# Output projection moved to split bf16 operands, weight low-half subtraction gathered on one engine, and layer-norm start-up regrouped

A Trainium2 kernel in raw Bass, reviewed for correctness before it was run.

## The reference

~~~python
import numpy as np
import jax
import jax.numpy as jnp
def _softmax(x, axis=-1):
    return jax.nn.softmax(x, axis=axis)
def _gelu(x):
    return jax.nn.gelu(x, approximate=True)
def _silu(x):
    return jax.nn.silu(x)
def _sigmoid(x):
    return jax.nn.sigmoid(x)
def _layernorm(x, axis=-1, eps=1e-05):
    m = jnp.mean(x, axis=axis, keepdims=True)
    v = jnp.var(x, axis=axis, keepdims=True)
    return (x - m) / jnp.sqrt(v + eps)
def _scatter_add(tgt, idx, src, axis=0):
    return tgt.at[idx].add(src)
def _segment_sum(src, seg, n):
    return jax.ops.segment_sum(src, seg, n)
kernel_name = 'mk_prb_d1_jaxref_r4_607e33'
def setup_inputs(seed: int=0):
    np.random.seed(seed)
    _w = jnp.asarray
    def _L0_attn_setup():
        import jax, jax.numpy as jnp
        import numpy as np
        EMBED_DIM = 256
        NUM_HEADS = 16
        HEAD_DIM = EMBED_DIM // NUM_HEADS
        SCALING = HEAD_DIM ** (-0.5)
        key = jax.random.key(seed)
        k1, k2, k3, k4, k5 = jax.random.split(key, 5)
        B, S, E, H = (2, 512, EMBED_DIM, NUM_HEADS)
        x = jax.random.normal(k1, (B, S, E), dtype=jnp.float32)
        W_A = jax.random.normal(k2, (H, E), dtype=jnp.float32) * E ** (-0.5)
        W_V = jax.random.normal(k3, (E, E), dtype=jnp.float32) * E ** (-0.5)
        W_O = jax.random.normal(k4, (E, E), dtype=jnp.float32) * E ** (-0.5)
        b_O = jax.random.normal(k5, (E,), dtype=jnp.float32) * 0.01
        return {'x': x, 'W_A': W_A, 'W_V': W_V, 'W_O': W_O, 'b_O': b_O}
    _L0_attn_in = _L0_attn_setup()
    def _L0_ffn_setup():
        import jax, jax.numpy as jnp
        import numpy as np
        B, S, D, E, K = (4, 512, 256, 8, 2)
        H = 4 * D
        key = jax.random.key(seed)
        k0, k1, k2, k3 = jax.random.split(key, 4)
        x = jax.random.normal(k0, (B, S, D), dtype=jnp.float32)
        router_w = jax.random.normal(k1, (E, D), dtype=jnp.float32) * 0.02
        w1 = jax.random.normal(k2, (E, H, D), dtype=jnp.float32) * 0.02
        w2 = jax.random.normal(k3, (E, D, H), dtype=jnp.float32) * 0.02
        return {'x': x, 'router_w': router_w, 'w1': w1, 'w2': w2}
    _L0_ffn_in = _L0_ffn_setup()
    _d = {'L0_attn_x': _L0_attn_in['x'], 'L0_attn_W_A': _L0_attn_in['W_A'], 'L0_attn_W_V': _L0_attn_in['W_V'], 'L0_attn_W_O': _L0_attn_in['W_O'], 'L0_attn_b_O': _L0_attn_in['b_O'], 'L0_ffn_router_w': _L0_ffn_in['router_w'], 'L0_ffn_w1': _L0_ffn_in['w1'], 'L0_ffn_w2': _L0_ffn_in['w2']}
    _x0 = _d['L0_attn_x']
    _d['L0_attn_x'] = jax.random.normal(jax.random.fold_in(jax.random.key(seed), 1), (4, 1024, 256), dtype=_x0.dtype)
    del _x0
    return _d
def reference(L0_attn_x, L0_attn_W_A, L0_attn_W_V, L0_attn_W_O, L0_attn_b_O, L0_ffn_router_w, L0_ffn_w1, L0_ffn_w2):
    def _L0_attn_ref(x, W_A, W_V, W_O, b_O):
        import jax, jax.numpy as jnp
        import numpy as np
        EMBED_DIM = 256
        NUM_HEADS = 16
        HEAD_DIM = EMBED_DIM // NUM_HEADS
        SCALING = HEAD_DIM ** (-0.5)
        B, S, E = x.shape
        H, D = (NUM_HEADS, HEAD_DIM)
        z = jnp.einsum('bse,he->bsh', x, W_A) * SCALING
        z = jax.nn.softmax(z, axis=1)
        zp = jnp.transpose(z, (0, 2, 1))
        i = jnp.arange(S)[:, None]
        j = jnp.arange(S)[None, :]
        idx = (i - j) % S
        tril = (j <= i).astype(x.dtype)
        roll = zp[:, :, idx] * tril
        v = jnp.einsum('bse,fe->bsf', x, W_V).reshape(B, S, H, D)
        out = jnp.einsum('bhij,bjhd->bihd', roll, v).reshape(B, S, E)
        return jnp.einsum('bse,fe->bsf', out, W_O) + b_O
    def _L0_ffn_ref(x, router_w, w1, w2):
        import jax, jax.numpy as jnp
        import numpy as np
        B, S, D, E, K = (4, 512, 256, 8, 2)
        H = 4 * D
        b, s, d = x.shape
        e = router_w.shape[0]
        logits = jnp.einsum('bsd,ed->bse', x, router_w)
        probs = jax.nn.softmax(logits, axis=-1)
        topk_vals, topk_idx = jax.lax.top_k(probs, K)
        x_flat = x.reshape(b * s, d)
        vals = topk_vals.reshape(b * s, K)
        idx = topk_idx.reshape(b * s, K)
        out = jnp.zeros_like(x_flat)
        for eid in range(e):
            w = jnp.sum(jnp.where(idx == eid, vals, jnp.zeros((), x.dtype)), axis=-1)
            h = jax.nn.gelu(x_flat @ w1[eid].T, approximate=False)
            y = h @ w2[eid].T
            out = out + w[:, None] * y
        return out.reshape(b, s, d)
    x = L0_attn_x
    xn = _layernorm(x, axis=-1)
    x = x + _L0_attn_ref(xn, L0_attn_W_A, L0_attn_W_V, L0_attn_W_O, L0_attn_b_O) + _L0_ffn_ref(xn, L0_ffn_router_w, L0_ffn_w1, L0_ffn_w2)
    return x
_drawn_inputs = setup_inputs
def setup_inputs(seed=0):
    import zlib
    import numpy as np
    out = dict(_drawn_inputs(seed))
    spreads = {}
    factors = {'L0_attn_W_A': 2.862, 'L0_attn_b_O': 5.825}
    for name, (base, spread) in spreads.items():
        noise = np.random.default_rng([zlib.crc32(name.encode()), seed]).standard_normal(out[name].shape)
        drawn = base * np.exp(spread * noise) if base else spread * noise
        out[name] = jnp.asarray(drawn.astype(out[name].dtype))
    for name, factor in factors.items():
        out[name] = (out[name] * factor).astype(out[name].dtype)
    return out
~~~

## The kernel before

This version passed the check below.

Parts that the change does not touch are left out, as marked.

~~~python
from contextlib import ExitStack
import concourse.bass as bass
from concourse import mybir
F32 = mybir.dt.float32
BF16 = mybir.dt.bfloat16
I32 = mybir.dt.int32
U32 = mybir.dt.uint32
ALU = mybir.AluOpType
ACT = mybir.ActivationFunctionType
AX = mybir.AxisListType
P = 128
B, S, D = 4, 1024, 256
NH, HD = 16, 16
NE, H = 8, 1024
TOK = B * S
NT = TOK // P
NJ = S // P
KD = D // P
KH = H // P
NP = NE + NH + D
TS = 256
NTILE = (2 * TOK) // TS + NE - 1
NCOL = NTILE * TS // P
ROW = D + NE
PADROWS = 2 * P
NZ = S + P
HG = NH // NJ
NU = B * NJ
LEAD = 3
SH = 6
MAYBE = NU + NJ - SH
LN = ((0, 4), (4, 8), (8, 16), (16, 24), (24, 32))
NPS = 4
LATE0 = 24
PIECE = 1024
NPIECE = NE * 2 * KD * H // PIECE
NSTG = 4
ON_POOL = NPIECE - 2
NB_E = 8
SCALE = float(HD) ** -0.5
EPS = 1e-5
C_ID, C_P, C_EW, C_S, C_PAD = 0, 128, 129, 137, 137 + NTILE
C_F = C_PAD + NCOL
C_UT, C_ONE, C_IR, C_IA = 0, 128, 256, 384
C_B = C_IA + NCOL
def build(nc, x, routerT, waT, wvT, woT, b_o, w1T, w2T, const_f, const_b, zeros, out):
    x_b = x.rearrange("(b t p) d -> b p t d", p=P, t=NJ)
# ... lines 48 to 52 left out
    with ExitStack() as ctx:
        xn_dram = nc.dram_tensor("xn_table", [TOK + PADROWS, ROW], F32).ap()
        z_dram = nc.dram_tensor("z_reversed", [B, NJ, HG, 2, NZ], BF16).ap()
        v_dram = nc.dram_tensor("v_halves", [B, P, 2 * NH * NJ * HD], BF16).ap()
# ... lines 57 to 59 left out
        def sb(name, shape, dt, zone=None):
# ... lines 61 to 66 left out
            return t
        w1s = sb("w1s", [P, NE, 2, KD, H], BF16)
        w2_at = cursor[0]
        w2s = sb("w2s", [P, NE, KH, 2 * D], BF16)
# ... lines 71 to 87 left out
        ohr = nc.alloc_sbuf_tensor_at("onehot_r", [P, 2 * NB_E, P], BF16, offset=zone[0])
        xnT = sb("xnT", [P, 2, KD, P], F32, zone)
        wcat = sb("w_cat", [P, KD, NP], F32, zone)
        lg = sb("logits", [P, NT, NE + NH], F32, zone)
        prob = sb("prob", [P, NT, NE], F32, zone)
# ... lines 93 to 110 left out
        y = sb("y", [P, 2, D], F32, zone)
        bo = sb("b_o", [P, D], F32, zone)
        assert zone[0] >= z_end
        xs = sb("x_sorted", [P, 2, 2, ROW], F32, zone)
        xT = sb("xT_split", [P, 2, KD, TS], BF16, zone)
        act = sb("gelu", [P, 2, 2 * TS], F32, zone)
        gh = sb("gelu_hi", [P, KH, TS], BF16, zone)
        gl = sb("gelu_lo", [P, KH, TS], BF16, zone)
        wo = sb("w_o", [P, KD, D], F32, zone)
        cursor[0] = max(front_end, zone[0])
        aoT = sb("attn_outT", [P, KD, P], F32)
        cf = sb("const_f", [P, C_F], F32)
        cb = sb("const_b", [P, C_B], BF16)
        st = sb("stats", [P, NJ, 6], F32)
        mv = sb("mean_var", [P, NT, 2], F32)
        std = sb("std", [P, NT], F32)
        rstd = sb("rstd", [P, NT], F32)
        zst = sb("z_stats", [NH, 4], F32)
        eps = sb("eps", [P, 1], F32)
        colA = sb("place_col", [P, 2 * NT], F32)
        colR = sb("place_row", [P, 2 * NT], F32)
        e8 = sb("per_expert", [P, 6, NE], F32)
        e8i = sb("per_expert_i", [P, 2, NE], I32)
        teoh = sb("tile_onehot", [P, NTILE, NE], F32)
        tef = sb("tile_expert_f", [P, NTILE], F32)
        tei = sb("tile_expert", [P, NTILE + 1], I32)
        idt = sb("list", [P, NCOL], U32)
        idxs = sb("gather_index", [P, 4, 2], U32)
        g8 = sb("gate8", [P, 2, NE], F32)
# ... lines 140 to 142 left out
        bank = [ctx.enter_context(nc.psum_tensor(f"bank{i}", [P, 512], F32)) for i in range(4)]
        psz = ctx.enter_context(nc.psum_tensor("bank45", [P, 2, 512], F32))
        bank6 = ctx.enter_context(nc.psum_tensor("bank6", [P, 512], F32))
        bank7 = ctx.enter_context(nc.psum_tensor("bank7", [P, 512], F32))
# ... lines 147 to 153 left out
        ps_x = bank6
        ps_ot, ps_o = bank7[:, 0:D], bank7[:, D:2 * D]
        ident = cf[:, C_ID:C_ID + P]
        def sems(text):
            return [ctx.enter_context(nc.semaphore(n)) for n in text.split()]
        const_in, w_in, wo_in, pads_out, x_out, xn_out, z_out, w8_out = sems(
            "const_in w_in wo_in pads_out x_out xn_out z_out w8_out")
        x_in = sems("x_in0 x_in1 x_in2 x_in3 x_in0b")
        stage_in = sems("stage_in0 stage_in1 stage_in2 stage_in3")
        T_in = sems("T_in0 T_in1")
        g_in = sems("g_in0 g_in1")
        v_out = sems("v_out1 v_out2 v_out3")
        v_in, acc_out = sems("v_in acc_out")
        eps_done, zpad_done, held_done, stats_done, aggr_done, std_done, rstd_done, xn_done = sems(
            "eps_done zpad_done held_done stats_done aggr_done std_done rstd_done xn_done")
        tp_done, xnT_done, proj_done, lg_done, vhi_done, post_done, whi_done, wlo_done, wlast_done = sems(
            "tp_done xnT_done proj_done lg_done vhi_done post_done whi_done wlo_done wlast_done")
        ztp_done, zmax_done, zneg_done, zexp_done, zrec_done, zhi_done, zsplit_done = sems(
            "ztp_done zmax_done zneg_done zexp_done zrec_done zhi_done zsplit_done")
        route, route_exp, rsub_done, mask_done, gates_done, cnt_done, oneh_done, first_done, tile_part, row_part, listmm_done, list_done = sems(
            "route route_exp rsub_done mask_done gates_done cnt_done oneh_done first_done tile_part row_part listmm_done list_done")
        idx_done, xtp_done, xhi_done, xlo_done, g1_done, gelu_done, glo_done, g2_done, ylo_done, y_done = sems(
            "idx_done xtp_done xhi_done xlo_done g1_done gelu_done glo_done g2_done ylo_done y_done")
        g8_done, gate_done, conv_done, aoevac_done, aocur_done, aotp_done, aoT_done, wo_done, at_done = sems(
            "g8_done gate_done conv_done aoevac_done aocur_done aotp_done aoT_done wo_done at_done")
        V_SLOT = (0, 1, 2, 1)
        def w_piece(c):
            m, e, f = c // (NPIECE // 2), c % (NPIECE // 2) // 2, c % 2
            s = stage[:, c % NSTG, :]
            if m == 0:
                return w1s[:, e, 0, f], w1s[:, e, 1, f], s, w1_v[e, f]
            half = w2s[:, e, f * KH // 2:(f + 1) * KH // 2]
            return half[:, :, 0:D], half[:, :, D:2 * D], s.rearrange("p (c d) -> p c d", d=D), w2_v[e, f]
        def piece_at(t):
# ... lines 188 to 192 left out
        def for_tiles(eng, run):
            def units(n, b, j):
                conv = (b, j + SH) if j + SH < NJ else (b + 1, j + SH - NJ)
                proj = (conv[0] - 1, conv[1])
                if isinstance(n, int):
                    conv, proj = conv if n + SH < NU else None, proj if 0 <= n + SH - NJ < NU else None
                run(n, b, j, conv, proj)
            for n in range(NJ):
                units(n, 0, n)
# ... lines 202 to 212 left out
        def _(sp):
# ... lines 214 to 231 left out
            def v_write(b):
                sp.wait_ge(post_done, NJ * (b + 1))
                sp.dma_start(v_dram[b], vb[V_SLOT[b]][:, :, :, :, :].rearrange("p l h j d -> p (l h j d)")
                             ).then_inc(v_out[b - 1], 16)
            rows_out(0)
            for b in range(B):
                if b + 1 < B:
                    rows_out(b + 1)
                if b >= 1:
                    z_write(b - 1)
                    if b == 1:
                        v_write(b)
            sp.wait_ge(whi_done, NPIECE - 2)
            v_write(2)
            v_write(3)
            sp.wait_ge(gates_done, 1)
            sp.dma_start(xn_w8[:, :, D:ROW], t8[:, :, :]).then_inc(w8_out, 16)
            def toeplitz(u, b, j):
                src = z_dram[b, j]
                src = bass.AP(src.tensor, src.offset, [[1, P], [NZ, HG * 2], [1, S]])
                sp.dma_start(tz[:, j % 2].rearrange("p h l s -> p (h l) s"), src).then_inc(T_in[j % 2], 16)
            def reload(b, j, last):
                sp.wait_ge(conv_done, NJ * b + j + 1)
                if j + 2 < NJ:
                    toeplitz(NJ * b + j + 2, b, j + 2)
                elif not last:
                    toeplitz(NJ * b + j + 2, b + 1, j + 2 - NJ)
                if j == NJ - 1 and not last:
                    sp.dma_start(vb[0][:, :, :, :, :].rearrange("p l h j d -> p (l h j d)"),
                                 v_dram[b + 1]).then_inc(v_in, 16)
            sp.wait_ge(wlo_done, ON_POOL)
            sp.wait_ge(wlast_done, NPIECE - ON_POOL)
            sp.wait_ge(z_out, 16 * (B - 1))
            toeplitz(0, 0, 0)
            toeplitz(1, 0, 1)
            for j in range(SH - 1):
                reload(0, j, False)
            z_write(B - 1)
            for b in range(B - 1):
                sp.wait_ge(v_out[b], 16)
            sp.wait_ge(list_done, 1)
            sp.wait_ge(z_out, 16 * B)
            sp.dma_start(wo[:, :, :], woT.rearrange("(k p) n -> p k n", p=P)).then_inc(wo_in, 16)
            sp.dma_start(bo[:, :], b_o.partition_broadcast(P)).then_inc(wo_in, 16)
            for b in range(B):
                sp.dma_start(out_b[b], x_cp[b]).then_inc(x_out, 16)
            for j in range(SH - 1, NJ):
                reload(0, j, False)
            with sp.Fori(1, B - 1) as b:
                for j in range(NJ):
                    reload(b, j, False)
            for j in range(NJ - 2):
                reload(B - 1, j, True)
        @block.gpsimd
        def _(pool):
            nc.gpsimd.memset(held[:, :], 0.0).then_inc(held_done, 1)
            nc.gpsimd.memset(zhl[:, :, S:NZ], 0.0).then_inc(zpad_done, 1)
            for c in range(ON_POOL):
                hi, lo, s, _src = w_piece(c)
                pool.wait_ge(whi_done, c + 1)
                nc.gpsimd.tensor_tensor(lo, s, hi, ALU.subtract).then_inc(wlo_done, 1)
            def hold(i, n):
                if not isinstance(n, int):
                    nc.gpsimd.tensor_tensor(held[:, i:i + 1], held[:, 4:5], held[:, 4:5], ALU.add)
            def gather(n, s, si):
                nc.gpsimd.tensor_copy(idxs[:, si, :], idt[:, bass.ds(2 * n, 2)]).then_inc(idx_done, 1)
                pool.wait_ge(idx_done, n + 1)
                hold(0, n)
                for m in range(2):
# ... lines 301 to 303 left out
                    ).then_inc(g_in[s], 16)
            def tile(n, b, j, conv, proj):
                before = acc_before(n, b, j)
                if not isinstance(n, int) or n + 2 < NTILE:
                    pool.wait_ge(gate_done, n + 1)
                    pool.wait_ge(xtp_done, n + 1)
                    gather(n + 2, j % 2, (j + 2) % 4)
                for m in range(2):
# ... lines 312 to 320 left out
                    ).then_inc(acc_out, 16)
                if proj and j % 2 == 1:
                    add_rows(*proj, before + 2)
                if isinstance(n, int) and n >= MAYBE - 1:
                    pool.wait_ge(acc_out, 16 * acc_before(n + 1, 0, 0))
            def add_rows(b, j, before):
                pool.wait_ge(at_done, NJ * b + j + 1)
                pool.wait_ge(acc_out, 16 * before)
                hold(3, b)
# ... lines 330 to 350 left out
        def _(a):
            def load_piece(c):
                if c >= NSTG:
                    a.wait_ge(wlo_done, c - NSTG + 1)
                _hi, _lo, s, src = w_piece(c)
                a.dma_start(s, src).then_inc(
                    stage_in[c % NSTG], 16)
            def split_hi(c):
                hi, _lo, s, _src = w_piece(c)
                a.wait_ge(stage_in[c % NSTG], 16 * (c // NSTG + 1))
                nc.scalar.activation(hi, s, ACT.Copy).then_inc(whi_done, 1)
            def std_of(g):
                lo, hi = LN[g]
                a.wait_ge(aggr_done, hi)
                nc.scalar.activation(std[:, lo:hi], mv[:, lo:hi, 1], ACT.Sqrt,
                                     bias=eps[:, :]).then_inc(std_done, 1)
            def turned_in(t):
                a.wait_ge(tp_done, t + 1)
                if t >= 2:
                    a.wait_ge(proj_done, t - 1)
                nc.scalar.activation(xnT[:, t % 2].rearrange("p k n -> p (k n)"), ps_t[t % 2][:, 0:D],
                                     ACT.Copy).then_inc(xnT_done, 1)
            def z_exp(b):
                a.wait_ge(zneg_done, b + 1)
# ... lines 375 to 379 left out
            def z_hi(b):
                a.wait_ge(zrec_done, b + 1)
                if b >= 1:
                    a.wait_ge(z_out, 16 * b)
                nc.scalar.activation(zhl[:, 0, 0:S], ez[:, :], ACT.Copy,
                                     scale=zst[:, 3:4]).then_inc(zhi_done, 1)
            def evacuate(n, b, j):
                a.wait_ge(conv_done, n + 1)
                if j == 0 and not (isinstance(b, int) and b == 0):
                    a.wait_ge(aocur_done, b)
                dst = ao_acc[:, :, HG * HD * j:HG * HD * (j + 1)].rearrange("p i (h d) -> p h i d", h=HG)
                nc.scalar.activation(dst, ps_c.rearrange("p (h i d) -> p h i d", h=HG, d=HD),
                                     ACT.Copy).then_inc(aoevac_done, 1)
            a.wait_ge(eps_done, 1)
            a.wait_ge(x_in[4], 16)
            for c in range(NSTG - 1):
                load_piece(c)
            std_of(0)
            turned_in(0)
            std_of(1)
            for t in range(NT):
                b, j = t // NJ, t % NJ
                if t + 1 < NT:
                    turned_in(t + 1)
                c = piece_at(t)
                if c is not None:
                    split_hi(c)
                    if c >= 1:
                        load_piece(c + 2)
                a.wait_ge(proj_done, t + 1)
                if j == 0 and b == 3:
                    a.wait_ge(v_out[0], 16)
                nc.scalar.activation(vb[V_SLOT[b]][:, 0, :, j, :],
                                     ps_p[t % NPS][:, NE + NH:NP].rearrange("p (h d) -> p h d", h=NH),
                                     ACT.Copy).then_inc(vhi_done, 1)
                if j == 2 and b >= 1:
                    z_exp(b - 1)
                if j == 5 and b >= 1:
                    z_hi(b - 1)
                if j == 0 and b + 2 < len(LN):
                    std_of(b + 2)
            a.wait_ge(xn_out, 16 * B)
            for c in range(LATE0, NPIECE):
                split_hi(c)
                if c + 2 < NPIECE:
                    load_piece(c + 2)
                if c == LATE0:
                    a.wait_ge(rsub_done, 1)
                    nc.scalar.activation(prob[:, :, :], prob[:, :, :], ACT.Exp).then_inc(route_exp, 1)
            for u in range(2 * NT // NB_E):
# ... lines 430 to 433 left out
                for i in range(0, NB_E, 2):
                    t = (NB_E * u + i) // 2
                    ins = nc.scalar.activation(oha[:, k + i:k + i + 2, 0, :], ohe[:, k + i:k + i + 2, :],
                                               ACT.Copy, scale=float(t + 1))
                ins.then_inc(tile_part, 1)
                if u == 0:
                    for b in range(B - 1):
# ... lines 441 to 446 left out
            def x_hi(n):
                a.wait_ge(xtp_done, n + 1)
                nc.scalar.activation(xT[:, 0].rearrange("p k n -> p (k n)"), ps_x[:, :],
                                     ACT.Copy).then_inc(xhi_done, 1)
            def tile(n, b, j, conv, proj):
                for q in range(4):
# ... lines 453 to 457 left out
                                         ACT.Gelu).then_inc(gelu_done, 1)
                if not isinstance(n, int) or n + 1 < NTILE:
                    x_hi(n + 1)
                if proj:
                    turned(*proj)
                if conv:
                    evacuate(n + SH, *conv)
                if isinstance(n, int) and n == 0:
                    a.wait_ge(wo_in, 32)
                for m in range(2):
                    a.wait_ge(gate_done, n + 1)
                    a.wait_ge(g2_done, 2 * n + m + 1)
                    nc.scalar.activation(yt[:, m, :], ps_y[m][:, D:2 * D], ACT.Copy,
                                         scale=gate[:, m:m + 1]).then_inc(ylo_done, 1)
            def turned(b, j):
                a.wait_ge(aotp_done, NJ * b + j + 1)
                nc.scalar.activation(aoT[:, :, ::-1], ps_ot.rearrange("p (k n) -> p k n", k=KD),
                                     ACT.Copy).then_inc(aoT_done, 1)
            for j in range(LEAD, SH - 1):
                evacuate(j, 0, j)
            a.wait_ge(list_done, 1)
            x_hi(0)
            evacuate(SH - 1, 0, SH - 1)
            for_tiles(a, tile)
        @block.tensor
        def _(pe):
            def turn(t):
                pe.wait_ge(xn_done, t + 1)
                if t >= 2:
                    pe.wait_ge(xnT_done, t - 1)
                for k in range(KD):
                    ins = nc.tensor.transpose(ps_t[t % 2][:, k * P:(k + 1) * P],
                                              xw[:, t, k * P:(k + 1) * P], ident)
                ins.then_inc(tp_done, 1)
            def z_turn(b):
                pe.wait_ge(lg_done, NJ * (b + 1))
                if b >= 1:
                    pe.wait_ge(zexp_done, b)
                for j in range(NJ):
                    ins = nc.tensor.transpose(psz[0:NH, j // 4, (j % 4) * P:(j % 4 + 1) * P],
                                              lg[:, NJ * b + j, NE:NE + NH], ident)
                ins.then_inc(ztp_done, 1)
            pe.wait_ge(const_in, 32)
            pe.wait_ge(w_in, 48)
            turn(0)
            for t in range(NT):
                if t + 1 < NT:
                    turn(t + 1)
                pe.wait_ge(xnT_done, t + 1)
                if t >= NPS:
                    pe.wait_ge(post_done, t - NPS + 1)
                for k in range(KD):
                    ins = nc.tensor.matmul(ps_p[t % NPS][:, 0:NP], xnT[:, t % 2, k, :], wcat[:, k, :],
                                           start=(k == 0), stop=(k == KD - 1))
                ins.then_inc(proj_done, 1)
                if t % NJ == 0 and t > 0:
                    z_turn(t // NJ - 1)
            z_turn(B - 1)
            def convolve(n, b, j):
# ... lines 517 to 519 left out
                if not (isinstance(n, int) and n == 0):
                    pe.wait_ge(aoevac_done, n)
                for h in range(HG):
                    for k in range(NJ):
                        for tl, vl in ((0, 0), (0, 1), (1, 0)):
                            v = vb[0][:, vl, HG * j + h, 0:NJ - k, :]
                            ins = nc.tensor.matmul(ps_c[:, h * P + k * HD:(h + 1) * P],
# ... lines 527 to 529 left out
                                                   stop=(k == NJ - 1 and tl == 1), skip_group_check=True)
                ins.then_inc(conv_done, 1)
            pe.wait_ge(mask_done, 1)
            pe.wait_ge(post_done, NT)
            prefix_t = prefix[:, :, :].rearrange("p e t -> p t e")
            nc.tensor.matmul(ps_cnt, cb[:, C_ONE:C_ONE + P], prefix[:, :, NT - 1],
                             start=True, stop=True).then_inc(cnt_done, 1)
            nc.tensor.matmul(ps_rank.rearrange("p (t e) -> p t e", e=NE), cb[:, C_ONE:C_ONE + P], prefix_t,
                             start=True, stop=False)
            nc.tensor.matmul(ps_rank, cb[:, C_UT:C_UT + P], maskb[:, :, :].rearrange("p t e -> p (t e)"),
                             start=False, stop=True).then_inc(cnt_done, 1)
            for u in range(2 * NT // NB_E):
                pe.wait_ge(tile_part, u + 1)
                pe.wait_ge(row_part, u + 1)
                for i in range(NB_E):
                    s = NB_E * (u % 2) + i
                    ins = nc.tensor.matmul(ps_list, ohr[:, s, :], oha[:, s].rearrange("p v c -> p (v c)"),
                                           start=(u == 0 and i == 0), stop=(NB_E * u + i == 2 * NT - 1),
                                           skip_group_check=True)
                ins.then_inc(listmm_done, 1)
                if u >= 3 and u % 2 == 1:
                    convolve(u // 2 - 1, 0, u // 2 - 1)
            def x_turn(n, s, k):
                pe.wait_ge(g_in[s], 32 * k + 32)
                if not (isinstance(n, int) and n == 0):
                    pe.wait_ge(xlo_done, n)
                for k in range(KD):
                    for m in range(2):
                        ins = nc.tensor.transpose(ps_x[:, k * TS + m * P:k * TS + (m + 1) * P],
                                                  xs[:, s, m, k * P:(k + 1) * P], ident)
                ins.then_inc(xtp_done, 1)
            def turn_out(b, j):
                if j == 0:
                    pe.wait_ge(aocur_done, b + 1)
                else:
                    pe.wait_ge(at_done, NJ * b + j)
                for c in range(KD):
                    ins = nc.tensor.transpose(ps_ot[:, c * P:(c + 1) * P], ao[:, j, c * P:(c + 1) * P], ident)
                ins.then_inc(aotp_done, 1)
            def project_out(b, j):
                pe.wait_ge(aoT_done, NJ * b + j + 1)
                for c in range(KD):
                    ins = nc.tensor.matmul(ps_o, aoT[:, c, :], wo[:, c, :], start=(c == 0), stop=(c == KD - 1))
                ins.then_inc(wo_done, 1)
            def tile(n, b, j, conv, proj):
                e = pe.value_load(tei[0:1, bass.ds(n, 1)], min_val=0, max_val=NE - 1)
                pe.wait_ge(xlo_done, n + 1)
                for q in range(4):
                    if q == 3:
                        pe.wait_ge(gelu_done, 4 * n + 1)
                    elif not (isinstance(n, int) and n == 0):
                        pe.wait_ge(gelu_done, 4 * n if q == 0 else 4 * n + q - 3)
                    for c in (2 * q, 2 * q + 1):
                        o = ps_h[q][:, (c % 2) * TS:(c % 2 + 1) * TS]
                        for k in range(KD):
                            for wl, xl in ((0, 0), (0, 1), (1, 0)):
                                ins = nc.tensor.matmul(o, w1s[:, e, wl, k, c * P:(c + 1) * P], xT[:, xl, k, :],
                                                       start=(k == 0 and wl + xl == 0),
                                                       stop=(k == KD - 1 and wl == 1))
                    ins.then_inc(g1_done, 1)
                if not isinstance(n, int) or n + 1 < NTILE:
                    x_turn(n + 1, (j + 1) % 2, (NJ // 2) * b + (j + 1) // 2)
                if proj:
                    turn_out(*proj)
                if conv:
                    convolve(n + SH, *conv)
                if isinstance(n, int) and n == 0:
                    pe.wait_ge(wo_in, 32)
                if proj and conv:
                    project_out(*proj)
                for m in range(2):
                    if m == 1 and proj and not conv:
                        project_out(*proj)
                    if not (isinstance(n, int) and n == 0):
                        pe.wait_ge(y_done, 2 * n + m - 1)
                    for c in range(KH):
                        if m == 0 and c % 2 == 0:
                            pe.wait_ge(glo_done, 4 * n + c // 2 + 1)
                        nc.tensor.matmul(ps_y[m], gh[:, c, m * P:(m + 1) * P], w2s[:, e, c, :],
                                         start=(c == 0), stop=False, skip_group_check=True)
                        ins = nc.tensor.matmul(ps_y[m][:, 0:D], gl[:, c, m * P:(m + 1) * P], w2s[:, e, c, 0:D],
                                               start=False, stop=(c == KH - 1), skip_group_check=True)
                    ins.then_inc(g2_done, 1)
            pe.wait_ge(wlo_done, ON_POOL)
            pe.wait_ge(wlast_done, NPIECE - ON_POOL)
            for j in range(LEAD, SH - 1):
                convolve(j, 0, j)
            pe.wait_ge(list_done, 1)
            pe.wait_ge(zexp_done, B)
            x_turn(0, 0, 0)
            convolve(SH - 1, 0, SH - 1)
            for_tiles(pe, tile)
        @block.vector
        def _(v):
# ... lines 624 to 631 left out
            def norm(t):
                for g, (lo, hi) in enumerate(LN):
                    if t == lo:
                        v.wait_ge(std_done, g + 1)
                        nc.vector.reciprocal(rstd[:, lo:hi], std[:, lo:hi]).then_inc(rstd_done, 1)
                        v.wait_ge(rstd_done, g + 1)
                nc.vector.tensor_scalar(xw[:, t, :], xw[:, t, :], mv[:, t, 0:1], rstd[:, t:t + 1],
                                        ALU.subtract, ALU.mult).then_inc(xn_done, 1)
            def post(t):
                slot = vb[V_SLOT[t // NJ]]
                v.wait_ge(vhi_done, t + 1)
                nc.vector.tensor_copy(lg[:, t, :], ps_p[t % NPS][:, 0:NE + NH]).then_inc(lg_done, 1)
                nc.vector.tensor_tensor(slot[:, 1, :, t % NJ, :],
                                        ps_p[t % NPS][:, NE + NH:NP].rearrange("p (h d) -> p h d", h=NH),
                                        slot[:, 0, :, t % NJ, :], ALU.subtract).then_inc(post_done, 1)
            def z_max(b):
                v.wait_ge(ztp_done, b + 1)
# ... lines 649 to 655 left out
            def z_low(b):
                v.wait_ge(zhi_done, b + 1)
                if b == 0:
                    v.wait_ge(zpad_done, 1)
                nc.vector.scalar_tensor_tensor(zhl[:, 1, 0:S], ez[:, :], zst[:, 3:4], zhl[:, 0, 0:S],
                                               ALU.mult, ALU.subtract).then_inc(zsplit_done, 1)
            nc.vector.memset(eps[:, :], EPS).then_inc(eps_done, 1)
            nc.vector.memset(first[:, :, :], 1.0).then_inc(first_done, 1)
            v.wait_ge(first_done, 1)
            nc.vector.memset(first[:, :, 0:1], 0.0).then_inc(first_done, 1)
            for lo, hi in LN[0:2]:
                for t in range(lo, hi):
                    stats(t)
                for t in range(lo, hi):
                    norm(t)
            for t in range(NJ, 2 * NJ):
                stats(t)
            for t in range(NT):
                b, j = t // NJ, t % NJ
                if b + 1 < B:
# ... lines 676 to 686 left out
            done = [0]
            def step(ins):
                done[0] += 1
                ins.then_inc(route, 1)
                v.wait_ge(route, done[0])
            def wide(col):
                return col.unsqueeze(2).to_broadcast([P, NT, NE])
            v.wait_ge(lg_done, NT)
            c = [c32[:, i, :] for i in range(4)]
            step(nc.vector.tensor_reduce(c[0], lg[:, :, 0:NE], AX.X, ALU.max))
            nc.vector.tensor_tensor(prob[:, :, :], lg[:, :, 0:NE], wide(c[0]), ALU.subtract).then_inc(rsub_done, 1)
            v.wait_ge(route_exp, 1)
            step(nc.vector.tensor_reduce(c[1], prob[:, :, :], AX.X, ALU.add))
# ... lines 700 to 728 left out
            step(nc.vector.tensor_tensor_scan(e[2], e[1], e[0], 0.0, ALU.mult, ALU.add))
            step(nc.vector.tensor_tensor(e[3], e[2], e[0], ALU.subtract))
            step(nc.vector.tensor_scalar(e[4], e[3], float(TS), None, ALU.mult))
            v.wait_ge(cnt_done, 2)
# ... lines 733 to 748 left out
                                        colA[:, k:k + NB_E].unsqueeze(2).to_broadcast([P, NB_E, NCOL]),
                                        ALU.is_equal)
                nc.vector.tensor_tensor(ohr[:, s:s + NB_E, :],
                                        cb[:, C_IR:C_IR + P].unsqueeze(1).to_broadcast([P, NB_E, P]),
                                        colR[:, k:k + NB_E].unsqueeze(2).to_broadcast([P, NB_E, P]),
                                        ALU.is_equal).then_inc(oneh_done, 1)
            for u in range(2 * NT // NB_E):
                one_hots(u)
                if u == 1:
                    for c in range(ON_POOL, NPIECE):
                        hi, lo, s, _src = w_piece(c)
                        v.wait_ge(whi_done, c + 1)
                        nc.vector.tensor_tensor(lo, s, hi, ALU.subtract).then_inc(wlast_done, 1)
                    step(nc.vector.memset(ge9[:, :, 0:1], 1.0))
                    step(nc.vector.memset(ge9[:, :, NE:NE + 1], 0.0))
                    step(nc.vector.tensor_tensor(
                        ge9[:, :, 1:NE], cf[:, C_S:C_S + NTILE].unsqueeze(2).to_broadcast([P, NTILE, NE - 1]),
                        e8[:, 2, 0:NE - 1].unsqueeze(1).to_broadcast([P, NTILE, NE - 1]), ALU.is_ge))
                    step(nc.vector.tensor_tensor(teoh[:, :, :], ge9[:, :, 0:NE], ge9[:, :, 1:NE + 1], ALU.subtract))
                    step(nc.vector.tensor_reduce(tef[:, :], ge9[:, :, 1:NE], AX.X, ALU.add))
                    step(nc.vector.tensor_copy(tei[:, 0:NTILE], tef[:, :]))
                    step(nc.vector.tensor_copy(tei[:, NTILE:NTILE + 1], e8[:, 2, NE - 1:NE]))
# ... lines 771 to 781 left out
            def x_lo(n):
                v.wait_ge(xhi_done, n + 1)
                nc.vector.tensor_tensor(xT[:, 1].rearrange("p k n -> p (k n)"), ps_x[:, :],
                                        xT[:, 0].rearrange("p k n -> p (k n)"), ALU.subtract).then_inc(xlo_done, 1)
            def gates(n, s, k):
                v.wait_ge(g_in[s], 32 * k + 32)
                nc.vector.tensor_tensor(g8[:, :, :], xs[:, s, :, D:ROW],
                                        teoh[:, bass.ds(n, 1), :].to_broadcast([P, 2, NE]),
                                        ALU.mult).then_inc(g8_done, 1)
                v.wait_ge(g8_done, n + 1)
                nc.vector.tensor_reduce(gate[:, :], g8[:, :, :], AX.X, ALU.add).then_inc(gate_done, 1)
            def rows(b, j):
                v.wait_ge(wo_done, NJ * b + j + 1)
                nc.vector.tensor_tensor(at[:, j % 4, :], ps_o, bo[:, :], ALU.add).then_inc(at_done, 1)
            def tile(n, b, j, conv, proj):
                if proj and proj[1] == 0:
                    v.wait_ge(aoevac_done, n + SH)
                    nc.vector.tensor_copy(ao[:, :, :], ao_acc[:, :, :]).then_inc(aocur_done, 1)
                for q in range(4):
                    v.wait_ge(gelu_done, 4 * n + q + 1)
                    nc.vector.tensor_tensor(gl[:, 2 * q:2 * q + 2, :].rearrange("p c n -> p (c n)"),
                                            act[:, q % 2, :],
                                            gh[:, 2 * q:2 * q + 2, :].rearrange("p c n -> p (c n)"),
                                            ALU.subtract).then_inc(glo_done, 1)
                more = not isinstance(n, int) or n + 1 < NTILE
                if more:
                    x_lo(n + 1)
                if proj and conv:
                    rows(*proj)
                if isinstance(n, int) and n == 0:
                    v.wait_ge(wo_in, 32)
                for m in range(2):
                    v.wait_ge(ylo_done, 2 * n + m + 1)
                    if not (isinstance(n, int) and n == 0):
                        static = isinstance(n, int)
                        at_end = acc_before(n - 1, b, j - 1) + 1 if j or static else acc_before(n, b, 0) - 2
                        v.wait_ge(acc_out, 16 * (at_end + m))
                    nc.vector.scalar_tensor_tensor(y[:, m, :], ps_y[m][:, 0:D], gate[:, m:m + 1], yt[:, m, :],
                                                   ALU.mult, ALU.add).then_inc(y_done, 1)
                    if m == 0 and proj and not conv:
                        rows(*proj)
                if more:
                    gates(n + 1, (j + 1) % 2, (NJ // 2) * b + (j + 1) // 2)
# ... lines 825 to 827 left out
def kernel(**inputs):
# ... lines 829 to 862 left out
    args = [nc.dram_tensor(n, a.shape, mb.dt.from_np(a.dtype), kind="ExternalInput").ap() for n, a in arrays.items()]
    args.append(nc.dram_tensor("out", (TOK + PADROWS, D), F32, kind="ExternalOutput").ap())
# ... lines 865 to 868 left out
~~~

## The change

The attention output projection ran as fp32 matmuls; it now splits both `w_o` and the transposed attention output into bf16 high and low halves and sums three bf16 products in PSUM, as the first expert GEMM already does. GpSimd now forms the low half of every expert weight piece, so the Vector engine no longer handles the last two and one semaphore goes away. The first layer-norm group is cut from four row tiles to two so that the first transpose starts sooner, and a dummy `Sqrt` brings the activation table in before the data arrives.

~~~diff
--- before.py
+++ after.py
@@ -28,15 +28,14 @@
 NU = B * NJ
 LEAD = 3
 SH = 6
 MAYBE = NU + NJ - SH
-LN = ((0, 4), (4, 8), (8, 16), (16, 24), (24, 32))
+LN = ((0, 2), (2, 4), (4, 8), (8, 16), (16, 24), (24, 32))
 NPS = 4
 LATE0 = 24
 PIECE = 1024
 NPIECE = NE * 2 * KD * H // PIECE
 NSTG = 4
-ON_POOL = NPIECE - 2
 NB_E = 8
 SCALE = float(HD) ** -0.5
 EPS = 1e-5
 C_ID, C_P, C_EW, C_S, C_PAD = 0, 128, 129, 137, 137 + NTILE
@@ -116,18 +115,20 @@
         act = sb("gelu", [P, 2, 2 * TS], F32, zone)
         gh = sb("gelu_hi", [P, KH, TS], BF16, zone)
         gl = sb("gelu_lo", [P, KH, TS], BF16, zone)
         wo = sb("w_o", [P, KD, D], F32, zone)
+        wos = sb("w_o_split", [P, 2, KD, D], BF16, zone)
         cursor[0] = max(front_end, zone[0])
-        aoT = sb("attn_outT", [P, KD, P], F32)
+        aoT = sb("attn_outT", [P, 2, KD, P], BF16)
         cf = sb("const_f", [P, C_F], F32)
         cb = sb("const_b", [P, C_B], BF16)
         st = sb("stats", [P, NJ, 6], F32)
         mv = sb("mean_var", [P, NT, 2], F32)
         std = sb("std", [P, NT], F32)
         rstd = sb("rstd", [P, NT], F32)
         zst = sb("z_stats", [NH, 4], F32)
         eps = sb("eps", [P, 1], F32)
+        warm = sb("warm", [P, 1], F32)
         colA = sb("place_col", [P, 2 * NT], F32)
         colR = sb("place_row", [P, 2 * NT], F32)
         e8 = sb("per_expert", [P, 6, NE], F32)
         e8i = sb("per_expert_i", [P, 2, NE], I32)
@@ -165,18 +166,18 @@
         v_out = sems("v_out1 v_out2 v_out3")
         v_in, acc_out = sems("v_in acc_out")
         eps_done, zpad_done, held_done, stats_done, aggr_done, std_done, rstd_done, xn_done = sems(
             "eps_done zpad_done held_done stats_done aggr_done std_done rstd_done xn_done")
-        tp_done, xnT_done, proj_done, lg_done, vhi_done, post_done, whi_done, wlo_done, wlast_done = sems(
-            "tp_done xnT_done proj_done lg_done vhi_done post_done whi_done wlo_done wlast_done")
+        tp_done, xnT_done, proj_done, lg_done, vhi_done, post_done, whi_done, wlo_done = sems(
+            "tp_done xnT_done proj_done lg_done vhi_done post_done whi_done wlo_done")
         ztp_done, zmax_done, zneg_done, zexp_done, zrec_done, zhi_done, zsplit_done = sems(
             "ztp_done zmax_done zneg_done zexp_done zrec_done zhi_done zsplit_done")
         route, route_exp, rsub_done, mask_done, gates_done, cnt_done, oneh_done, first_done, tile_part, row_part, listmm_done, list_done = sems(
             "route route_exp rsub_done mask_done gates_done cnt_done oneh_done first_done tile_part row_part listmm_done list_done")
         idx_done, xtp_done, xhi_done, xlo_done, g1_done, gelu_done, glo_done, g2_done, ylo_done, y_done = sems(
             "idx_done xtp_done xhi_done xlo_done g1_done gelu_done glo_done g2_done ylo_done y_done")
-        g8_done, gate_done, conv_done, aoevac_done, aocur_done, aotp_done, aoT_done, wo_done, at_done = sems(
-            "g8_done gate_done conv_done aoevac_done aocur_done aotp_done aoT_done wo_done at_done")
+        g8_done, gate_done, conv_done, aoevac_done, aocur_done, aotp_done, aoT_hi_done, aoT_done, wo_hi_done, wo_split, wo_done, at_done = sems(
+            "g8_done gate_done conv_done aoevac_done aocur_done aotp_done aoT_hi_done aoT_done wo_hi_done wo_split wo_done at_done")
         V_SLOT = (0, 1, 2, 1)
         def w_piece(c):
             m, e, f = c // (NPIECE // 2), c % (NPIECE // 2) // 2, c % 2
             s = stage[:, c % NSTG, :]
@@ -258,10 +259,9 @@
                     toeplitz(NJ * b + j + 2, b + 1, j + 2 - NJ)
                 if j == NJ - 1 and not last:
                     sp.dma_start(vb[0][:, :, :, :, :].rearrange("p l h j d -> p (l h j d)"),
                                  v_dram[b + 1]).then_inc(v_in, 16)
-            sp.wait_ge(wlo_done, ON_POOL)
-            sp.wait_ge(wlast_done, NPIECE - ON_POOL)
+            sp.wait_ge(wlo_done, NPIECE)
             sp.wait_ge(z_out, 16 * (B - 1))
             toeplitz(0, 0, 0)
             toeplitz(1, 0, 1)
             for j in range(SH - 1):
@@ -285,9 +285,9 @@
         @block.gpsimd
         def _(pool):
             nc.gpsimd.memset(held[:, :], 0.0).then_inc(held_done, 1)
             nc.gpsimd.memset(zhl[:, :, S:NZ], 0.0).then_inc(zpad_done, 1)
-            for c in range(ON_POOL):
+            for c in range(NPIECE):
                 hi, lo, s, _src = w_piece(c)
                 pool.wait_ge(whi_done, c + 1)
                 nc.gpsimd.tensor_tensor(lo, s, hi, ALU.subtract).then_inc(wlo_done, 1)
             def hold(i, n):
@@ -390,14 +390,16 @@
                 dst = ao_acc[:, :, HG * HD * j:HG * HD * (j + 1)].rearrange("p i (h d) -> p h i d", h=HG)
                 nc.scalar.activation(dst, ps_c.rearrange("p (h i d) -> p h i d", h=HG, d=HD),
                                      ACT.Copy).then_inc(aoevac_done, 1)
             a.wait_ge(eps_done, 1)
+            nc.scalar.activation(warm[:, :], eps[:, :], ACT.Sqrt)
             a.wait_ge(x_in[4], 16)
             for c in range(NSTG - 1):
                 load_piece(c)
             std_of(0)
             turned_in(0)
             std_of(1)
+            std_of(2)
             for t in range(NT):
                 b, j = t // NJ, t % NJ
                 if t + 1 < NT:
                     turned_in(t + 1)
@@ -415,10 +417,10 @@
                 if j == 2 and b >= 1:
                     z_exp(b - 1)
                 if j == 5 and b >= 1:
                     z_hi(b - 1)
-                if j == 0 and b + 2 < len(LN):
-                    std_of(b + 2)
+                if j == 0 and b + 1 < B:
+                    std_of(b + 3)
             a.wait_ge(xn_out, 16 * B)
             for c in range(LATE0, NPIECE):
                 split_hi(c)
                 if c + 2 < NPIECE:
@@ -463,17 +465,18 @@
                 if conv:
                     evacuate(n + SH, *conv)
                 if isinstance(n, int) and n == 0:
                     a.wait_ge(wo_in, 32)
+                    nc.scalar.activation(wos[:, 0], wo[:, :, :], ACT.Copy).then_inc(wo_hi_done, 1)
                 for m in range(2):
                     a.wait_ge(gate_done, n + 1)
                     a.wait_ge(g2_done, 2 * n + m + 1)
                     nc.scalar.activation(yt[:, m, :], ps_y[m][:, D:2 * D], ACT.Copy,
                                          scale=gate[:, m:m + 1]).then_inc(ylo_done, 1)
             def turned(b, j):
                 a.wait_ge(aotp_done, NJ * b + j + 1)
-                nc.scalar.activation(aoT[:, :, ::-1], ps_ot.rearrange("p (k n) -> p k n", k=KD),
-                                     ACT.Copy).then_inc(aoT_done, 1)
+                nc.scalar.activation(aoT[:, 0, :, ::-1], ps_ot.rearrange("p (k n) -> p k n", k=KD),
+                                     ACT.Copy).then_inc(aoT_hi_done, 1)
             for j in range(LEAD, SH - 1):
                 evacuate(j, 0, j)
             a.wait_ge(list_done, 1)
             x_hi(0)
@@ -568,9 +571,11 @@
                 ins.then_inc(aotp_done, 1)
             def project_out(b, j):
                 pe.wait_ge(aoT_done, NJ * b + j + 1)
                 for c in range(KD):
-                    ins = nc.tensor.matmul(ps_o, aoT[:, c, :], wo[:, c, :], start=(c == 0), stop=(c == KD - 1))
+                    for al, wl in ((0, 0), (0, 1), (1, 0)):
+                        ins = nc.tensor.matmul(ps_o, aoT[:, al, c, :], wos[:, wl, c, :],
+                                               start=(c == 0 and al + wl == 0), stop=(c == KD - 1 and al == 1))
                 ins.then_inc(wo_done, 1)
             def tile(n, b, j, conv, proj):
                 e = pe.value_load(tei[0:1, bass.ds(n, 1)], min_val=0, max_val=NE - 1)
                 pe.wait_ge(xlo_done, n + 1)
@@ -593,9 +598,9 @@
                     turn_out(*proj)
                 if conv:
                     convolve(n + SH, *conv)
                 if isinstance(n, int) and n == 0:
-                    pe.wait_ge(wo_in, 32)
+                    pe.wait_ge(wo_split, 1)
                 if proj and conv:
                     project_out(*proj)
                 for m in range(2):
                     if m == 1 and proj and not conv:
@@ -609,10 +614,9 @@
                                          start=(c == 0), stop=False, skip_group_check=True)
                         ins = nc.tensor.matmul(ps_y[m][:, 0:D], gl[:, c, m * P:(m + 1) * P], w2s[:, e, c, 0:D],
                                                start=False, stop=(c == KH - 1), skip_group_check=True)
                     ins.then_inc(g2_done, 1)
-            pe.wait_ge(wlo_done, ON_POOL)
-            pe.wait_ge(wlast_done, NPIECE - ON_POOL)
+            pe.wait_ge(wlo_done, NPIECE)
             for j in range(LEAD, SH - 1):
                 convolve(j, 0, j)
             pe.wait_ge(list_done, 1)
             pe.wait_ge(zexp_done, B)
@@ -662,9 +666,9 @@
             nc.vector.memset(eps[:, :], EPS).then_inc(eps_done, 1)
             nc.vector.memset(first[:, :, :], 1.0).then_inc(first_done, 1)
             v.wait_ge(first_done, 1)
             nc.vector.memset(first[:, :, 0:1], 0.0).then_inc(first_done, 1)
-            for lo, hi in LN[0:2]:
+            for lo, hi in LN[0:3]:
                 for t in range(lo, hi):
                     stats(t)
                 for t in range(lo, hi):
                     norm(t)
@@ -754,12 +758,8 @@
                                         ALU.is_equal).then_inc(oneh_done, 1)
             for u in range(2 * NT // NB_E):
                 one_hots(u)
                 if u == 1:
-                    for c in range(ON_POOL, NPIECE):
-                        hi, lo, s, _src = w_piece(c)
-                        v.wait_ge(whi_done, c + 1)
-                        nc.vector.tensor_tensor(lo, s, hi, ALU.subtract).then_inc(wlast_done, 1)
                     step(nc.vector.memset(ge9[:, :, 0:1], 1.0))
                     step(nc.vector.memset(ge9[:, :, NE:NE + 1], 0.0))
                     step(nc.vector.tensor_tensor(
                         ge9[:, :, 1:NE], cf[:, C_S:C_S + NTILE].unsqueeze(2).to_broadcast([P, NTILE, NE - 1]),
@@ -805,12 +805,18 @@
                                             ALU.subtract).then_inc(glo_done, 1)
                 more = not isinstance(n, int) or n + 1 < NTILE
                 if more:
                     x_lo(n + 1)
+                if proj:
+                    v.wait_ge(aoT_hi_done, NJ * proj[0] + proj[1] + 1)
+                    nc.vector.tensor_tensor(aoT[:, 1, :, ::-1], ps_ot.rearrange("p (k n) -> p k n", k=KD),
+                                            aoT[:, 0, :, ::-1], ALU.subtract).then_inc(aoT_done, 1)
                 if proj and conv:
                     rows(*proj)
                 if isinstance(n, int) and n == 0:
                     v.wait_ge(wo_in, 32)
+                    v.wait_ge(wo_hi_done, 1)
+                    nc.vector.tensor_tensor(wos[:, 1], wo[:, :, :], wos[:, 0], ALU.subtract).then_inc(wo_split, 1)
                 for m in range(2):
                     v.wait_ge(ylo_done, 2 * n + m + 1)
                     if not (isinstance(n, int) and n == 0):
                         static = isinstance(n, int)
~~~

## The check

The check is the build for the chip, then a run in the instruction-level simulator with its race detector on. The run must end, and the outputs must be finite and agree with the reference within bounds. The ways it can end:

A. it passes
B. a data race: two accesses to the same memory (SBUF, PSUM or DRAM) that nothing orders, a PSUM bank conflict among them
C. a semaphore race: a wait that different increments can meet, or an increment or clear that is not ordered with a wait and can change what the wait sees
D. deadlock or hang: instructions wait on each other for ever, whether the build finds the cycle, the simulator stops, or the run times out
E. NaN or inf turns up in an output or on the way
F. wrong values: finite, but they differ from the reference by more than the check allows
G. a read of memory that was never written or still holds another tile's data, or an access out of bounds
H. the build refuses the kernel: no space, an operand or instruction that the hardware rules do not allow, or a check of the builder such as low-precision accumulation
I. the chip stops the program with an error

## The review, before the run

**aoT, two halves, single buffered.** This is the riskiest part.
- ACT writes `aoT[:, 0, :, ::-1]` and signals `aoT_hi_done`. Vector waits for `NJ * proj[0] + proj[1] + 1`, writes `aoT[:, 1, :, ::-1]` and signals `aoT_done`. PE's `project_out` waits for that, so both halves are covered transitively.
- For reuse at p+1, ACT waits on `aotp_done`. PE issues that transpose after `project_out(p)`, and `turn_out` also waits for `at_done` ≥ p+1, or for `aocur_done` when j is 0. The old reads by PE and by Vector are both finished by then.

**Bank 7 (`ps_ot` and `ps_o`).** Vector is a new reader of `ps_ot`.
- ACT's read precedes it through `aoT_hi_done`. PE writes `ps_o` only after `aoT_done`. The next transpose into `ps_ot` follows `project_out(p)` in PE order.
- Between the two PE steps come `convolve` or GEMM2, and neither touches bank 7, which `ps_ot` and `ps_o` fill completely. No two engines meet in the bank.

**Accumulation.** There are six matmuls. Start is set only at c=0, (0,0) and stop only at c=1, (1,0). The whole-bank clearing of written bits at start harms nothing, since `ps_ot` has already been consumed.

**Deadlock in a tile.**
- With conv: PE runs GEMM1, `x_turn`, `turn_out`, `convolve`, `project_out`. Vector runs the gl splits, `x_lo`, the aoT low half, `rows`. ACT runs gelu, `x_hi`, `turned`, `evacuate`. Everything Vector needs before `aoT_done` is issued by PE before `project_out`.
- Without conv (n=26..33), `project_out` follows GEMM2 m=0, and `rows` follows y m=0. That order also closes.
- At n=0 there is no proj; the first is n=2. The chain `wo_in` 32, `wo_hi_done`, `wo_split`, GEMM2, `ylo_done` is acyclic. SP issues the `wo` load after conv 5 and `list_done`, and neither depends on tile 0.

**Weights.**
- NPIECE = 8·2·2·1024/1024 = 32. Pool now increments `wlo_done` 32 times, and SP and PE wait for 32.
- ACT's `load_piece(31)` needs 28. Pool's pieces 30 and 31 need only `whi_done`, and ACT's late loop needs nothing that Pool does after its pieces.
- Toeplitz loads still start only after all stage reads, since each Pool subtract follows the matching `whi_done`.
- Vector loses its `whi_done` wait. Its later shared work is reached through other waits, such as `gelu_done`, `xhi_done` and `ylo_done`.

**Layer norm.**
- The groups end at 2, 4, 8, 16, 24, 32. ACT issues `std_of` 0, 1, 2, then `std_of(b + 3)` for b=0..2, which gives 3, 4, 5. All six are issued in order.
- Vector does stats 0–1, norm, stats 2–3, norm, stats 4–7, norm. `std_of(1)` sits behind `turned_in(0)`, which of the layer-norm work needs only norm(0). `norm` and `rstd_done` count by group index.

**The warm-up.** `eps_done` is awaited, and `warm` has no other user. `Sqrt` without a bias operand takes the same form as the existing `Exp`, but runs much earlier.

**Space and aliasing.**
- `aoT` stays 1024 bytes per partition (2·2·128·2 against 2·128·4). `wos` adds 2048 bytes to the overlaid zone.
- The two weight tables take 131072 bytes. Adding stage, V slots and main-phase buffers as far as the shown shapes allow gives about 210 KB, against the about 208 KiB usable that the Trainium skill's SBUF page gives. The omitted allocations make this an estimate.
- The region under `wos` holds at most routing scratch. ACT writes it after `list_done`, `wo_in` and the first gathers, so earlier users are finished.

**Dtypes and layout.** Both halves are written reversed, and the low half subtracts the reversed high half, so elements line up with `ps_ot`. Vector takes one PSUM input. Both matmul operands are bf16.

**Numerics.** Only lo·lo is dropped, roughly 2^-16 relative, as in the GEMMs that already pass.

**Least trusted place:** the extra 2 KiB of `wos` in the zone, because the layout lines are not all visible.

A 86%, B 3%, C 1%, D 2%, E 1%, F 1%, G 1%, H 4%, I 1%

Forecast: A

## The result

The version passed the check.

## Why

**The two halves of `aoT`.** The buffer is single, and a chain of semaphores orders it.
- ACT writes `aoT[:, 0, :, ::-1]` and raises `aoT_hi_done`. Vector waits for that count, writes `aoT[:, 1, :, ::-1]` and raises `aoT_done`. PE's `pe.wait_ge(aoT_done, NJ * b + j + 1)` therefore covers both writes.
- The next ACT write waits for `aotp_done`. PE raises that with a transpose issued after `project_out` of the previous block, which itself followed `aoT_done`. So Vector's read of the high half and PE's reads of both halves come before the overwrite.
- Had `project_out` waited on `aoT_hi_done`, PE could have read the low half while Vector wrote it. Had the low half dropped `::-1` on either side, each low element would have been stored at another column, or formed with another column's high half, giving wrong sums.

**Bank 7.** `ps_ot` and `ps_o` fill it, and Vector now reads `ps_ot` after ACT does. PE's next write to that bank is `ps_o`, behind `aoT_done`. The work between, `convolve` or the second GEMM, uses other PSUM names, whose banks are defined in lines left out.

**No cycle through Vector.** `project_out` now depends on Vector. Before the low-half subtract, Vector needs the gelu results, ACT's `x_hi(n + 1)` for `x_lo(n + 1)`, `aoT_hi_done` from `turned` and, where `proj[1]` is 0, the evacuation made in the tile before. PE has issued the matmuls, `x_turn` and `turn_out` behind these before it reaches `project_out`. In ACT, `turned` precedes `evacuate`.

**Weight pieces.** NPIECE is 8·2·2·1024/1024 = 32, so Pool raises `wlo_done` 32 times. SP and PE wait for `NPIECE`. Pieces 30 and 31 are the two halves of `w2` for expert 7 (30 % 16 // 2 = 7). In SP, a wait left at 30 would have let the Toeplitz loads start before Pool's subtractions for them had read the stage. ACT's last `load_piece(31)` needs 28, which Pool reaches with no help from ACT's later work.

**Layer-norm groups.** ACT issues groups 0, 1, 2 and then `std_of(b + 3)` for b = 0, 1, 2, so each of the six is done once and in order. Vector's `LN[0:3]` covers row tiles 0 to 7, as the first two groups did before. Had the line stayed `std_of(b + 2)` with the new table, group 2 would have run twice. `std_done` would have reached 4 while `std[:, 8:16]` was unwritten, and `norm(8)` waits for just that 4.

**`w_o` split.** ACT converts after `wo_in` 32 and raises `wo_hi_done`. Vector subtracts and raises `wo_split`, and PE waits for that in tile 0. The first `project_out` is in tile 2, since n + SH - NJ must reach 0.

**Numbers.** Start is set only for the first of the six products and stop only for the last. The dropped product is low by low, the term the first expert GEMM already dropped in the version that passed.

**What is not settled.** The offsets of the overlaid zone are left out, so the pass, not the text, shows that `wos` fits and lies over nothing live. The body of `stats` is left out too, so the `aggr_done` counts are inferred. No speed was shown, and the slips above were not run.

## On a chip

The pass does not show that the early `Sqrt`, the smaller first group or the bf16 projection saves time on a chip; no timing is shown. Moving the last two subtractions to GpSimd may also cost some: the Trainium skill's SBUF page says a Vector instruction with two SBUF inputs contends with a GpSimd instruction that reads SBUF. The accuracy of `Sqrt` and `Gelu` on a chip is likewise not shown here.

## The review in hindsight

The forecast was right. The deciding step was following `aoT_done` from ACT to Vector and checking that everything Vector needs first is issued by PE before `project_out`, in tiles with and without a convolution. Counting 32 increments of `wlo_done` and six calls of `std_of` closed the other two edits.

At least one statement went further than its evidence. "The region under `wos` holds at most routing scratch" rests on offsets that are left out, and the space figure of "about 210 KB" against about 208 KiB was too close to decide anything. The review did call this its least trusted place and labelled the figure an estimate, so the weakness was declared.

The reuse argument for `aoT` also cites `at_done` and `aocur_done`. PE's own order, with `project_out` before the next `turn_out`, already supplies that edge; the two waits are still needed, since they keep the next transpose off bank 7 until Vector has read `ps_o`.

## What to carry to other kernels

When a buffer gains a second writer on another engine, check that the consumer's wait covers both writers, as the last writer's signal does where that writer has waited for the first, and check that neither writer needs anything the consumer issues after that wait. When work moves between engines and a semaphore disappears, recount the increments and every wait on the one that remains. When a table of groups grows, check each place that indexes it by offset: a repeated index can satisfy a counting wait while the data it stands for is missing.
